# A change to a kernel

A Trainium2 kernel in raw Bass. Each change is traced through the code before it is run; then its result is given, and at the end why.

## The inputs

From the reference program:

~~~python
kernel_name = 'mk_dlrm_tower_d1_rec_r8_43e828'
~~~

The reference program's inputs, by name, type and shape:

~~~text
dense_ctx: float32 [512, 16]
ids: int32 [512, 39]
tbl_0: float32 [125000, 32]
tbl_1: float32 [1000, 32]
tbl_2: float32 [1250, 32]
tbl_3: float32 [12500, 32]
tbl_4: float32 [1250, 32]
tbl_5: float32 [12500, 32]
tbl_6: float32 [125000, 32]
tbl_7: float32 [1250, 32]
tbl_8: float32 [1250, 32]
tbl_9: float32 [12500, 32]
tbl_10: float32 [125000, 32]
tbl_11: float32 [125000, 32]
tbl_12: float32 [12500, 32]
tbl_13: float32 [1000, 32]
tbl_14: float32 [12500, 32]
tbl_15: float32 [125000, 32]
tbl_16: float32 [12500, 32]
tbl_17: float32 [12500, 32]
tbl_18: float32 [12500, 32]
tbl_19: float32 [1250, 32]
tbl_20: float32 [12500, 32]
tbl_21: float32 [12500, 32]
tbl_22: float32 [1250, 32]
tbl_23: float32 [125000, 32]
tbl_24: float32 [1000, 32]
tbl_25: float32 [12500, 32]
tbl_26: float32 [12500, 32]
tbl_27: float32 [1000, 32]
tbl_28: float32 [1000, 32]
tbl_29: float32 [12500, 32]
tbl_30: float32 [12500, 32]
tbl_31: float32 [1000, 32]
tbl_32: float32 [1000, 32]
tbl_33: float32 [1000, 32]
tbl_34: float32 [12500, 32]
tbl_35: float32 [1250, 32]
tbl_36: float32 [12500, 32]
tbl_37: float32 [12500, 32]
tbl_38: float32 [1250, 32]
W_top1: float32 [757, 512]
b_top1: float32 [512]
W_top2: float32 [512, 256]
b_top2: float32 [256]
W_top3: float32 [256, 1]
L0_rec_w: float32 [32, 741, 32]
~~~

## The kernel

This version passes the check below.

~~~python
import numpy as np
from contextlib import ExitStack
import concourse.bass as bass
import concourse.mybir as mybir
BATCH = 512
ITEMS = 39
DIM = 32
DENSE = 16
HIDDEN1 = 512
HIDDEN2 = 256
LANES = 128
QUAD = 4
BATCH_TILES = BATCH // LANES
BLOCKS = -(-ITEMS // QUAD)
LAST_BLOCK = BLOCKS - 1
LAST = ITEMS - 1
CHUNK_TILES = 16
STAGED = CHUNK_TILES // QUAD
WINDOW = 2 * DIM + QUAD
M1 = HIDDEN1 // LANES
M2 = HIDDEN2 // LANES
def pair_index(i, j):
    return i * (2 * ITEMS - i - 1) // 2 + j - i - 1
def mixed_of(n):
    return n // 2 if n < LAST_BLOCK else LAST_BLOCK // 2
def plan_tiles():
    lower_inside = [(3, {1: 1, 2: 2}), (0, {3: 3}), (1, {0: 0})]
    lower_mixed = (2, {0: 0, 1: 1})
    upper_inside = [(1, {0: 0, 3: 3}), (2, {1: 1}), (3, {2: 2})]
    upper_mixed = (0, {2: 2, 3: 3})
    def moved(n, one):
        return QUAD * n + one[0], {q: QUAD * n + i for q, i in one[1].items()}
    tiles = []
    for j in range(ITEMS):
        n = j // QUAD
        tiles += [(("block", b), [(j, {q: QUAD * b + q for q in range(QUAD)})]) for b in range(n)]
        if j % QUAD == QUAD - 1:
            upper = n % 2 or n == LAST_BLOCK - 1
            inside = upper_inside if upper else lower_inside
            tiles.append((("block", n), [moved(n, one) for one in inside]))
            if n % 2:
                tiles.append((("mixed", mixed_of(n)), [moved(n - 1, lower_mixed), moved(n, upper_mixed)]))
        elif j == LAST - 1:
            tiles.append((("mixed", mixed_of(n)), [moved(n, (1, {0: 0})), moved(n - 1, upper_mixed)]))
        elif j == LAST:
            tiles.append((("block", n), [moved(n, lower_mixed)]))
    return [t for k in range(0, len(tiles), 2) for t in sorted(tiles[k:k + 2], key=lambda t: factor_slot(t[0]))]
def factor_slot(factor):
    kind, k = factor
    return k if kind == "block" else BLOCKS + k % MIXED_SLOTS
MIXED_SLOTS = 2
MIXED = mixed_of(LAST_BLOCK) + 1
TILES = plan_tiles()
N_TILES = len(TILES)
PASSES = [(s, j, pairs) for s, (factor, passes) in enumerate(TILES) for j, pairs in passes]
UNITS = N_TILES // 2
ROUNDS = -(-N_TILES // QUAD)
W_CHUNKS = -(-len(PASSES) // CHUNK_TILES)
W_SLOTS = 2
CHUNK_ROUNDS = DIM // QUAD
Z_CHUNKS = -(-ROUNDS // CHUNK_ROUNDS)
Z_LAST_ROUND = [min(CHUNK_ROUNDS * (c + 1), ROUNDS) - 1 for c in range(Z_CHUNKS)]
DENSE_HALF = DENSE // 2
DENSE_ROW = DIM - DENSE_HALF
assert N_TILES % QUAD == 2 and QUAD * (ROUNDS - 1) <= DIM * (Z_CHUNKS - 1) + DENSE_ROW
PRODUCT_SLOTS = 4
SPLIT_SLOTS = 3
LOOKED_UP = 2 * QUAD
SHORT_ROWS = 1000
TABLE_CHUNKS = 8
CHUNK_ROWS = SHORT_ROWS // TABLE_CHUNKS
HALVES = 2
HALF_CHUNKS = TABLE_CHUNKS // HALVES
ONE_HOT_SLOTS = 4
LAST_LOOKED_UP = (LOOKED_UP - 2, LOOKED_UP - 1)
GATHERED_BLOCK = LOOKED_UP // QUAD
assert CHUNK_ROWS <= LANES and CHUNK_ROWS * TABLE_CHUNKS == SHORT_ROWS
assert {tuple(sorted((i, j))) for s, j, pairs in PASSES for i in pairs.values()} == {
    (i, j) for j in range(ITEMS) for i in range(j)}
def units_before(c):
    return PASSES[min(CHUNK_TILES * (c + 1), len(PASSES)) - 1][0] // 2 + 1
def z_place(s):
    r = s // QUAD
    return r // CHUNK_ROUNDS, s % QUAD, QUAD * (r % CHUNK_ROUNDS)
def first_round(wanted):
    return min(s for s, t in enumerate(TILES) if wanted(t)) // QUAD
LAST_MADE = ("block", GATHERED_BLOCK - 1)
def plan_turns():
    pairs = [(j, j + 1) for j in range(0, LAST - 2, 2)] + [(LAST - 2,), (LAST - 1,), (LAST,)]
    uses = []
    for pair in pairs:
        uses.append((first_round(lambda t: any(j in pair for j, _ in t[1])), ("items", pair)))
    for n in range(GATHERED_BLOCK, BLOCKS):
        uses.append((first_round(lambda t: t[0] == ("block", n) or t[0] == ("mixed", mixed_of(n)) and n * QUAD in
                                 [i - i % QUAD for _, p in t[1] for i in p.values()]), ("block", n)))
    ahead, turns, free = [], [None] * ROUNDS, ROUNDS - 1
    for use, turn in sorted(uses, reverse=True):
        r = min(use - (1 if use < 8 else 2), free)
        if r > 0:
            turns[r], free = turn, r - 1
        else:
            ahead.insert(0, turn)
    place = ahead.index(("items", LAST_LOOKED_UP))
    ahead[place:place] = [("block", n) for n in range(GATHERED_BLOCK - 1)]
    ahead.append(LAST_MADE)
    return ahead, turns
TURNS_AHEAD, TURNS = plan_turns()
assert TURNS[1][0] == "items"
TURN_ORDER = TURNS_AHEAD + [t for t in TURNS if t]
TURN_INDEX = {t: k for k, t in enumerate(TURN_ORDER)}
ITEM_TURN = {j: TURN_INDEX[t] for t in TURN_ORDER if t[0] == "items" for j in t[1]}
ITEM_PAIRS = [t[1] for t in TURN_ORDER if t[0] == "items"]
LAST_TURN_ROUND = max(r for r in range(ROUNDS) if TURNS[r])
IN_TURNING_BANK = [t for t in TURN_ORDER
                   if t != LAST_MADE and (t[0] == "block" or t[1][0] >= LOOKED_UP)]
GATHERED_PAIRS = [pair for pair in ITEM_PAIRS if pair[0] >= LOOKED_UP]
MIXED_UNIT = {t[0][1]: s // 2 for s, t in enumerate(TILES) if t[0][0] == "mixed"}
EARLY_CHUNKS = 2
def first_chunk(m):
    return EARLY_CHUNKS if m >= 2 else 0
def plan_fillers():
    def halves(m, c):
        return [(m, c, None)] if c in (0, first_chunk(m)) else [(m, c, half) for half in range(2)]
    fillers, queue = [None] * ROUNDS, []
    resume = 0
    waiting = [part for c in range(EARLY_CHUNKS, Z_CHUNKS - 1) for part in halves(2, c)]
    for r in range(ROUNDS):
        if r - 2 in Z_LAST_ROUND[:-1]:
            c = Z_LAST_ROUND.index(r - 2)
            queue += [part for m in ((2, 3) if c < EARLY_CHUNKS else (0, 1)) for part in halves(m, c)]
            if c == EARLY_CHUNKS - 1:
                queue += [part for done in range(EARLY_CHUNKS) for m in (0, 1) for part in halves(m, done)]
        if r > LAST_TURN_ROUND and not queue and r - 2 >= Z_LAST_ROUND[waiting[0][1]]:
            queue.append(waiting.pop(0))
        if queue and r >= resume and (not TURNS[r] or TURNS[r][0] == "items"):
            fillers[r] = queue.pop(0)
            if fillers[r] == (3, EARLY_CHUNKS - 1, 1):
                resume = r + 3
    return fillers, queue + waiting
FILLERS, UNFILLED = plan_fillers()
EARLY_ROUND = FILLERS.index((3, EARLY_CHUNKS - 1, 1))
W_CUT_HALVES = [4, 7, 12, 15]
W_HEADS_AHEAD = {0: (0, 1), 2: (2, 3)}
W_CUT_AHEAD = len(W_CUT_HALVES)
W_CUT_ROUND = {2 * (c - W_CUT_AHEAD) + 1: c for c in range(W_CUT_AHEAD, W_CHUNKS)}
def one_hot_index(pair, half, j):
    return HALVES * pair[0] + 2 * half + j - pair[0]
FIRST_PAIRS = sum(kind == "items" for kind, _ in TURNS_AHEAD)
def build(nc, order, dense_t, ids, short_ids, short_tables, table_rows, tables, w_tiles, w1, b1, w2, b2, w3,
          identity, summing, placing, selecting, out):
    f32 = mybir.dt.float32
    f32r = mybir.dt.float32r
    ALU = mybir.AluOpType
    ACT = mybir.ActivationFunctionType
    with ExitStack() as stack:
        def sbuf(name, shape, dtype=f32):
            return stack.enter_context(nc.sbuf_tensor(name, shape, dtype))
        def psum(name, shape):
            return stack.enter_context(nc.psum_tensor(name, shape, f32))
        def sem(name):
            return stack.enter_context(nc.semaphore(name))
        ids_sb = sbuf("ids_sb", [LANES, BATCH_TILES, ITEMS], mybir.dt.int32)
        identity_sb = sbuf("identity_sb", [LANES, LANES])
        identity_r = sbuf("identity_r", [LANES, LANES], f32r)
        summing_sb = sbuf("summing_sb", [LANES, WINDOW])
        placing_sb = sbuf("placing_sb", [DENSE, 2, DIM])
        dense_sb = sbuf("dense_sb", [DENSE, BATCH])
        selecting_sb = sbuf("selecting_sb", [2 * DIM, (2 * QUAD - 1) * DIM])
        selecting_r = sbuf("selecting_r", [2 * DIM, (2 * QUAD - 1) * DIM], f32r)
        table_rows_sb = sbuf("table_rows_sb", [CHUNK_ROWS, TABLE_CHUNKS])
        rows_sb = sbuf("rows_sb", [LANES, BLOCKS - GATHERED_BLOCK, BATCH_TILES, QUAD, DIM])
        split_sb = sbuf("split_sb", [LANES, SPLIT_SLOTS, BATCH_TILES, 2, 2, DIM], f32r)
        stack_sb = sbuf("stack_sb", [LANES, ITEMS, BATCH], f32r)
        factor_sb = sbuf("factor_sb", [LANES, BLOCKS + MIXED_SLOTS, BATCH])
        w_raw = sbuf("w_raw", [LANES, 2, STAGED * LANES])
        w_head = sbuf("w_head", [LANES, 2, STAGED * LANES], f32r)
        w_rest = sbuf("w_rest", [LANES, 2, STAGED * LANES], f32r)
        w_parts = nc.dram_tensor("w_parts", (2, W_CHUNKS, LANES, STAGED * LANES), f32).ap()
        w_sb = sbuf("w_sb", [LANES, W_SLOTS, CHUNK_TILES, LANES], f32r)
        product_sb = sbuf("product_sb", [LANES, PRODUCT_SLOTS, 2, BATCH])
        z_w1_sb = sbuf("z_w1_sb", [LANES, 2 * Z_CHUNKS, BATCH])
        z_sb = z_w1_sb[:, 0:Z_CHUNKS, :]
        w1_sb = z_w1_sb[:, Z_CHUNKS:2 * Z_CHUNKS, :]
        short_ids_sb = z_w1_sb[0:CHUNK_ROWS, 0:LOOKED_UP, :].bitcast(mybir.dt.int32)
        short_raw = z_w1_sb[0:CHUNK_ROWS, LOOKED_UP:LOOKED_UP + LOOKED_UP // 2, :].rearrange(
            "p s (k c d) -> p (s k) c d", k=2, c=TABLE_CHUNKS)
        short_split = stack_sb[0:CHUNK_ROWS, ITEMS - LOOKED_UP:ITEMS, :].rearrange(
            "p s (c k) -> p s c k", c=TABLE_CHUNKS)
        one_hot_at = ITEMS - LOOKED_UP - ONE_HOT_SLOTS * HALF_CHUNKS
        one_hot_sb = stack_sb[0:CHUNK_ROWS, one_hot_at:ITEMS - LOOKED_UP, :].rearrange(
            "p (s c) b -> p s c b", s=ONE_HOT_SLOTS)
        w2_sb = sbuf("w2_sb", [LANES, M1, HIDDEN2])
        w3_sb = sbuf("w3_sb", [LANES, M2])
        b1_sb = sbuf("b1_sb", [LANES, M1])
        b2_sb = sbuf("b2_sb", [LANES, M2])
        early_sb = sbuf("early_sb", [LANES, 2, BATCH])
        rows_flat = rows_sb[:].rearrange("p n t q d -> p (n t q d)")
        hidden1_sb = rows_flat[:, 0:M1 * BATCH].rearrange("p (m b) -> p m b", m=M1)
        hidden2_sb = rows_flat[:, M1 * BATCH:(M1 + M2) * BATCH].rearrange("p (m b) -> p m b", m=M2)
        y_sb = rows_flat[0:1, (M1 + M2) * BATCH:(M1 + M2 + 1) * BATCH]
        u_ps = psum("u_ps", [LANES, 4, BATCH])
        z_ps = psum("z_ps", [LANES, BATCH])
        turn_ps = psum("turn_ps", [LANES, BATCH])
        hidden_ps = psum("hidden_ps", [LANES, 2, BATCH])
        ending = 2 * ((UNITS - 1) % 2)
        free = 2 - ending
        hidden1_ps = [hidden_ps[:, 0, :], hidden_ps[:, 1, :], turn_ps[:], u_ps[:, free, :]]
        hidden2_ps = [u_ps[:, free + 1, :], u_ps[:, ending, :]]
        y_ps = u_ps[0:1, ending + 1, :]
        ids_loaded = sem("ids_loaded")
        constants_loaded = sem("constants_loaded")
        CONSTANT_LOADS = 3 * 16
        constants_rounded = sem("constants_rounded")
        table_rows_loaded = sem("table_rows_loaded")
        short_tables_loaded = [sem(f"short_tables_loaded_{p}") for p in range(2)]
        short_ids_loaded = [sem(f"short_ids_loaded_{p}") for p in range(LOOKED_UP // 2)]
        one_hots_made = sem("one_hots_made")
        one_hots_used = sem("one_hots_used")
        w1_loaded = sem("w1_loaded")
        tail_loaded = sem("tail_loaded")
        gathered = {j: sem(f"gathered_{j}") for j in range(LOOKED_UP, ITEMS)}
        heads_cut = sem("heads_cut")
        rests_cut = sem("rests_cut")
        turned = sem("turned")
        lifted = sem("lifted")
        mixed_made = sem("mixed_made")
        w_loaded = [sem(f"w_loaded_{s}") for s in range(2)]
        w_heads_cut = sem("w_heads_cut")
        w_rests_cut = sem("w_rests_cut")
        w_stored = [sem(f"w_stored_{s}") for s in range(2)]
        w_spread = [sem(f"w_spread_{s}") for s in range(W_SLOTS)]
        u_made = sem("u_made")
        multiplied = sem("multiplied")
        summed = sem("summed")
        z_kept = sem("z_kept")
        last_block_cleared = sem("last_block_cleared")
        early_made = sem("early_made")
        early_kept = sem("early_kept")
        hidden1_made = sem("hidden1_made")
        hidden1_summed = sem("hidden1_summed")
        hidden1_kept = sem("hidden1_kept")
        hidden2_made = sem("hidden2_made")
        hidden2_kept = sem("hidden2_kept")
        y_made = sem("y_made")
        y_kept = sem("y_kept")
        stored = sem("stored")
        TAIL_LOADS = 6 * 16
        block = stack.enter_context(nc.Block())
        def pair_rows(pair):
            q = pair[0] % QUAD
            return rows_sb[:, pair[0] // QUAD - GATHERED_BLOCK, :, q:q + len(pair), :]
        def looked_up(pair):
            return pair[0] < LOOKED_UP
        def block_ps(n):
            return hidden_ps[:, 0, :] if ("block", n) == LAST_MADE else turn_ps[:]
        def look_up_ps(j):
            return u_ps[0:2 * DIM, j % 4, :]
        def split_slot(pair):
            return split_sb[:, GATHERED_PAIRS.index(pair) % SPLIT_SLOTS, :, 0:len(pair)]
        @block.gpsimd
        def _(pool):
            pool.wait_ge(ids_loaded, 16)
            for j in range(LOOKED_UP, ITEMS):
                for t in range(BATCH_TILES):
                    pool.indirect_dma_start(
                        rows_sb[:, j // QUAD - GATHERED_BLOCK, t, j % QUAD, :], None, tables[j],
                        bass.IndirectOffsetOnAxis(ap=ids_sb[:, t, order[j]:order[j] + 1], axis=0),
                    ).then_inc(gathered[j], 16)
        @block.sync
        def _(sp):
            def load_short_ids(p):
                sp.dma_start(short_ids_sb[:, 2 * p:2 * p + 2, :],
                             short_ids[2 * p:2 * p + 2, :].partition_broadcast(CHUNK_ROWS)
                             ).then_inc(short_ids_loaded[p], 16)
            def load_short_tables(k, first, end):
                sp.dma_start(short_raw[:, first:end],
                             short_tables[first:end].rearrange("s (p c) d -> p s c d", c=TABLE_CHUNKS)
                             ).then_inc(short_tables_loaded[k], 16)
            sp.dma_start(ids_sb[:], ids.rearrange("(t p) f -> p t f", p=LANES)).then_inc(ids_loaded, 16)
            load_short_ids(0)
            sp.dma_start(table_rows_sb[:], table_rows).then_inc(table_rows_loaded, 16)
            load_short_tables(0, 0, 2)
            for c in range(2):
                sp.dma_start(w_raw[:, c, :], w_tiles[c]).then_inc(w_loaded[c], 16)
            load_short_ids(1)
            load_short_tables(1, 2, LOOKED_UP)
            for constant_sb, constant in ((identity_sb, identity), (selecting_sb, selecting), (summing_sb, summing)):
                sp.dma_start(constant_sb[:], constant).then_inc(constants_loaded, 16)
            for p in range(2, LOOKED_UP // 2):
                load_short_ids(p)
            def store_parts(c):
                sp.wait_ge(w_heads_cut, c + 1)
                sp.dma_start(w_parts[0, c], w_head[:, c % 2, :].bitcast(f32)).then_inc(w_stored[c % 2], 16)
                sp.wait_ge(w_rests_cut, c + 1)
                sp.dma_start(w_parts[1, c], w_rest[:, c % 2, :].bitcast(f32)).then_inc(w_stored[c % 2], 16)
                if c + 2 < W_CHUNKS:
                    sp.dma_start(w_raw[:, c % 2, :], w_tiles[c + 2]).then_inc(w_loaded[c % 2], 16)
            def spread(c):
                sp.wait_ge(w_stored[c % 2], 32 * (c // 2 + 1))
                if c >= W_SLOTS:
                    sp.wait_ge(u_made, units_before(c - W_SLOTS))
                for copy in range(QUAD):
                    sp.dma_start(
                        w_sb[DIM * copy:DIM * (copy + 1), c % W_SLOTS, :, :].bitcast(f32)
                        .rearrange("a (g t) m -> a g (t m)", g=QUAD),
                        w_parts[copy // 2, c].rearrange("(g a) m -> a g m", g=QUAD),
                    ).then_inc(w_spread[c % W_SLOTS], 16)
            for c in range(W_SLOTS):
                store_parts(c)
                spread(c)
            for c in range(W_SLOTS, W_CUT_AHEAD):
                store_parts(c)
            sp.dma_start(w2_sb[:], w2.rearrange("(m p) n -> p m n", p=LANES)).then_inc(tail_loaded, 16)
            sp.dma_start(w3_sb[:], w3).then_inc(tail_loaded, 16)
            sp.dma_start(b1_sb[:], b1).then_inc(tail_loaded, 16)
            sp.dma_start(b2_sb[:], b2).then_inc(tail_loaded, 16)
            sp.dma_start(dense_sb[:], dense_t).then_inc(tail_loaded, 16)
            sp.dma_start(placing_sb[:], placing).then_inc(tail_loaded, 16)
            sp.wait_ge(one_hots_made, LOOKED_UP * HALVES)
            sp.dma_start(w1_sb, w1.rearrange("c p n -> p c n")).then_inc(w1_loaded, 16)
            spread_round = {c: (units_before(c - W_SLOTS) - 1) // 2 for c in range(W_SLOTS, W_CHUNKS)}
            for r in range(ROUNDS):
                if r in W_CUT_ROUND:
                    store_parts(W_CUT_ROUND[r])
                for c in range(W_SLOTS, W_CHUNKS):
                    if spread_round[c] == r:
                        spread(c)
            sp.wait_ge(y_kept, 1)
            sp.dma_start(out, y_sb).then_inc(stored, 16)
            sp.wait_ge(stored, 16)
        @block.scalar
        def _(act):
            def cut_w_heads(c):
                act.wait_ge(w_loaded[c % 2], 16 * (c // 2 + 1))
                if c >= 2:
                    act.wait_ge(w_stored[c % 2], 32 * (c // 2))
                act.activation(w_head[:, c % 2, :], w_raw[:, c % 2, :], ACT.Copy).then_inc(w_heads_cut, 1)
            def cut_item_heads(turn):
                pair = turn[1]
                p = ITEM_PAIRS.index(pair)
                if looked_up(pair):
                    act.wait_ge(short_tables_loaded[min(pair[0], 1)], 16)
                    act.activation(short_split[:, pair[0]:pair[-1] + 1, :, 0:DIM],
                                   short_raw[:, pair[0]:pair[-1] + 1], ACT.Copy).then_inc(heads_cut, 1)
                    return
                g = GATHERED_PAIRS.index(pair)
                if g >= SPLIT_SLOTS:
                    act.wait_ge(turned, TURN_INDEX["items", GATHERED_PAIRS[g - SPLIT_SLOTS]] + 1)
                for j in pair:
                    act.wait_ge(gathered[j], 16 * BATCH_TILES)
                act.activation(split_slot(pair)[:, :, :, 0, :], pair_rows(pair), ACT.Copy).then_inc(heads_cut, 1)
            def lift(turn):
                kind, k = turn
                act.wait_ge(turned, TURN_INDEX[turn] + 1)
                if kind == "items" and looked_up(k):
                    for j in k:
                        for low in (0, 2 * DIM):
                            last = act.activation(stack_sb[low:low + 2 * DIM, j, :], look_up_ps(j), ACT.Copy)
                    last.then_inc(lifted, 1)
                elif kind == "items":
                    for i, j in enumerate(k):
                        for low in (0, 2 * DIM):
                            last = act.activation(stack_sb[low:low + 2 * DIM, j, :],
                                                  turn_ps[2 * DIM * i:2 * DIM * (i + 1), :], ACT.Copy)
                    last.then_inc(lifted, 1)
                elif k < LAST_BLOCK:
                    act.activation(factor_sb[:, k, :], block_ps(k), ACT.Copy).then_inc(lifted, 1)
                else:
                    act.activation(factor_sb[0:2 * DIM, k, :], turn_ps[0:2 * DIM, :],
                                   ACT.Copy).then_inc(lifted, 1)
            def mix(m):
                lower, upper = (2 * m, 2 * m + 1) if 2 * m + 1 < LAST_BLOCK else (LAST_BLOCK, 2 * m)
                act.wait_ge(lifted, max(TURN_INDEX["block", n] for n in (lower, upper)) + 1)
                if m >= MIXED_SLOTS:
                    act.wait_ge(multiplied, MIXED_UNIT[m - MIXED_SLOTS] + 1)
                for low, n in ((0, lower), (2 * DIM, upper)):
                    last = act.activation(factor_sb[low:low + 2 * DIM, factor_slot(("mixed", m)), :],
                                          factor_sb[low:low + 2 * DIM, n, :], ACT.Copy)
                last.then_inc(mixed_made, 1)
            def keep_z(c):
                act.wait_ge(summed, Z_LAST_ROUND[c] + 1)
                act.activation(z_sb[:, c, :], z_ps[:], ACT.Copy).then_inc(z_kept, 1)
            def lift_and_mix(turn):
                lift(turn)
                if turn[0] == "block" and turn[1] % 2:
                    mix(mixed_of(turn[1]))
            for pair in ITEM_PAIRS[:2]:
                cut_item_heads(("items", pair))
            for turn in TURNS_AHEAD:
                if turn[0] == "items":
                    p = ITEM_PAIRS.index(turn[1])
                    for c in W_HEADS_AHEAD.get(p, ()):
                        cut_w_heads(c)
                    if p == 0:
                        act.wait_ge(constants_loaded, CONSTANT_LOADS)
                        act.activation(identity_r[:], identity_sb[:], ACT.Copy).then_inc(constants_rounded, 1)
                        act.activation(selecting_r[:], selecting_sb[:], ACT.Copy).then_inc(constants_rounded, 1)
                    if p + 2 <= FIRST_PAIRS:
                        cut_item_heads(("items", ITEM_PAIRS[p + 2]))
                lift_and_mix(turn)
            for r in range(ROUNDS):
                if r + 1 in W_CUT_ROUND:
                    cut_w_heads(W_CUT_ROUND[r + 1])
                if 0 < r < ROUNDS - 1 and TURNS[r + 1] and TURNS[r + 1][0] == "items":
                    cut_item_heads(TURNS[r + 1])
                if TURNS[r]:
                    lift_and_mix(TURNS[r])
                if r - 1 in Z_LAST_ROUND:
                    keep_z(Z_LAST_ROUND.index(r - 1))
                if r - 1 == EARLY_ROUND:
                    act.wait_ge(early_made, 2)
                    act.activation(early_sb[:], hidden_ps[:], ACT.Copy).then_inc(early_kept, 1)
            keep_z(Z_CHUNKS - 1)
            act.wait_ge(tail_loaded, TAIL_LOADS)
            for m in range(M1):
                if m < 2:
                    act.wait_ge(hidden1_made, m + 1)
                    source = hidden1_ps[m]
                else:
                    act.wait_ge(hidden1_summed, m - 1)
                    source = hidden1_sb[:, m, :]
                act.activation(hidden1_sb[:, m, :], source, ACT.Relu,
                               bias=b1_sb[:, m:m + 1]).then_inc(hidden1_kept, 1)
            for m in range(M2):
                act.wait_ge(hidden2_made, m + 1)
                act.activation(hidden2_sb[:, m, :], hidden2_ps[m], ACT.Relu,
                               bias=b2_sb[:, m:m + 1]).then_inc(hidden2_kept, 1)
            act.wait_ge(y_made, 1)
            act.activation(y_sb, y_ps, ACT.Copy).then_inc(y_kept, 1)
        @block.vector
        def _(dve):
            dve.memset(factor_sb[2 * DIM:LANES, LAST_BLOCK, :], 0.0).then_inc(last_block_cleared, 1)
            def cut_w_rests(c):
                dve.wait_ge(w_heads_cut, c + 1)
                dve.tensor_tensor(w_rest[:, c % 2, :], w_raw[:, c % 2, :], w_head[:, c % 2, :].bitcast(f32),
                                  ALU.subtract).then_inc(w_rests_cut, 1)
            def cut_item_rests(turn):
                pair = turn[1]
                dve.wait_ge(heads_cut, ITEM_PAIRS.index(pair) + 1)
                if looked_up(pair):
                    part = short_split[:, pair[0]:pair[-1] + 1]
                    dve.tensor_tensor(part[:, :, :, DIM:2 * DIM], short_raw[:, pair[0]:pair[-1] + 1],
                                      part[:, :, :, 0:DIM].bitcast(f32), ALU.subtract).then_inc(rests_cut, 1)
                    return
                slot = split_slot(pair)
                dve.tensor_tensor(slot[:, :, :, 1, :], pair_rows(pair), slot[:, :, :, 0, :].bitcast(f32),
                                  ALU.subtract).then_inc(rests_cut, 1)
            def multiply(k):
                factors = [TILES[s][0] for s in (2 * k, 2 * k + 1)]
                low, high = (factor_slot(f) for f in factors)
                if low == high:
                    factor = factor_sb[:, low:low + 1, :].broadcast_to([LANES, 2, BATCH])
                else:
                    factor = factor_sb[:, low:high + 1:high - low, :]
                dve.wait_ge(u_made, k + 1)
                for f in factors:
                    if f[0] == "block":
                        dve.wait_ge(lifted, TURN_INDEX[f] + 1)
                    else:
                        dve.wait_ge(mixed_made, f[1] + 1)
                    if f == ("block", LAST_BLOCK):
                        dve.wait_ge(last_block_cleared, 1)
                if k >= PRODUCT_SLOTS:
                    dve.wait_ge(summed, (k - PRODUCT_SLOTS) // 2 + 1)
                half = 2 * (k % 2)
                dve.tensor_tensor(product_sb[:, k % PRODUCT_SLOTS, :, :], u_ps[:, half:half + 2, :],
                                  factor, ALU.mult).then_inc(multiplied, 1)
            def make_one_hots(j, half, n):
                before = n - ONE_HOT_SLOTS
                p, place = divmod(before, 2 * HALVES)
                if before >= 0 and place < 2 * HALVES - 1:
                    dve.wait_ge(one_hots_used, (2 * HALVES - 1) * p + place + 1)
                elif before >= 0:
                    dve.wait_ge(turned, TURN_INDEX["items", (2 * p, 2 * p + 1)] + 1)
                for k in range(HALF_CHUNKS):
                    c = HALF_CHUNKS * half + k
                    last = dve.tensor_scalar(one_hot_sb[:, n % ONE_HOT_SLOTS, k, :], short_ids_sb[:, j, :],
                                             table_rows_sb[:, c:c + 1], None, ALU.is_equal)
                last.then_inc(one_hots_made, 1)
            dve.wait_ge(table_rows_loaded, 16)
            for pair in ITEM_PAIRS[:FIRST_PAIRS]:
                if not looked_up(pair):
                    cut_item_rests(("items", pair))
                    continue
                dve.wait_ge(short_ids_loaded[pair[0] // 2], 16)
                for half in range(HALVES):
                    for j in pair:
                        n = one_hot_index(pair, half, j)
                        make_one_hots(j, half, n)
                        if n % (2 * HALVES) == 0:
                            cut_item_rests(("items", pair))
                        if n in W_CUT_HALVES:
                            cut_w_rests(W_CUT_HALVES.index(n))
            for r in range(ROUNDS):
                multiply(2 * r)
                if r + 1 < ROUNDS and TURNS[r + 1] and TURNS[r + 1][0] == "items":
                    cut_item_rests(TURNS[r + 1])
                if r in W_CUT_ROUND:
                    cut_w_rests(W_CUT_ROUND[r])
                if 2 * r + 1 < UNITS:
                    multiply(2 * r + 1)
            dve.wait_ge(early_kept, 1)
            for m in (2, 3):
                dve.wait_ge(hidden1_made, m + 1)
                dve.tensor_tensor(hidden1_sb[:, m, :], hidden1_ps[m], early_sb[:, m - 2, :],
                                  ALU.add).then_inc(hidden1_summed, 1)
        @block.tensor
        def _(pe):
            def turn(what):
                kind, k = what
                look_up = kind == "items" and looked_up(k)
                if look_up and k[0] >= 4:
                    pe.wait_ge(lifted, TURN_INDEX["items", (k[0] - 4, k[1] - 4)] + 1)
                elif what in IN_TURNING_BANK[1:]:
                    pe.wait_ge(lifted, TURN_INDEX[IN_TURNING_BANK[IN_TURNING_BANK.index(what) - 1]] + 1)
                if kind == "items" and looked_up(k):
                    pe.wait_ge(rests_cut, ITEM_PAIRS.index(k) + 1)
                    for half in range(HALVES):
                        if k == LAST_LOOKED_UP and half:
                            pe.wait_ge(lifted, TURN_INDEX["items", (LOOKED_UP - 4, LOOKED_UP - 3)] + 1)
                            contract(0)
                        for i, j in enumerate(k):
                            n = one_hot_index(k, half, j)
                            pe.wait_ge(one_hots_made, n + 1)
                            for m in range(HALF_CHUNKS):
                                c = HALF_CHUNKS * half + m
                                last = nc.tensor.matmul(
                                    look_up_ps(j),
                                    short_split[:, j, c, :],
                                    one_hot_sb[:, n % ONE_HOT_SLOTS, m, :],
                                    start=c == 0, stop=c == TABLE_CHUNKS - 1)
                            if (half, i) != (HALVES - 1, 1):
                                last.then_inc(one_hots_used, 1)
                elif kind == "items":
                    pe.wait_ge(rests_cut, ITEM_PAIRS.index(k) + 1)
                    for t in range(BATCH_TILES):
                        source = split_slot(k)[:, t]
                        last = nc.tensor.matmul(turn_ps[0:2 * DIM * len(k), LANES * t:LANES * (t + 1)],
                                                source.rearrange("p i h d -> p (i h d)"), identity_r[:],
                                                start=True, stop=True)
                elif k < GATHERED_BLOCK:
                    if k == 0:
                        pe.wait_ge(constants_loaded, CONSTANT_LOADS)
                        pe.wait_ge(constants_rounded, 2)
                    pe.wait_ge(lifted, max(ITEM_TURN[j] for j in range(QUAD * k, QUAD * (k + 1))) + 1)
                    for q in range(QUAD):
                        last = nc.tensor.matmul(block_ps(k), selecting_r[:, DIM * (QUAD - 1 - q):DIM * (2 * QUAD - 1 - q)],
                                                stack_sb[0:2 * DIM, QUAD * k + q, :],
                                                start=q == 0, stop=q == QUAD - 1)
                else:
                    items = QUAD if k < LAST_BLOCK else 2
                    for j in range(QUAD * k, QUAD * k + items):
                        pe.wait_ge(gathered[j], 16 * BATCH_TILES)
                    for t in range(BATCH_TILES):
                        last = nc.tensor.transpose(turn_ps[0:items * DIM, LANES * t:LANES * (t + 1)],
                                                   rows_sb[:, k - GATHERED_BLOCK, t, 0:items, :].rearrange("p q d -> p (q d)"),
                                                   identity_sb[:])
                last.then_inc(turned, 1)
            first_pass = [0]
            for _, passes in TILES:
                first_pass.append(first_pass[-1] + len(passes))
            def contract(k):
                if k >= 2:
                    pe.wait_ge(multiplied, k - 1)
                for s in (2 * k, 2 * k + 1):
                    passes = TILES[s][1]
                    for n, (j, _) in enumerate(passes):
                        c, slot = divmod(first_pass[s] + n, CHUNK_TILES)
                        if slot == 0:
                            pe.wait_ge(w_spread[c % W_SLOTS], 16 * QUAD * (c // W_SLOTS + 1))
                        pe.wait_ge(lifted, ITEM_TURN[j] + 1)
                        last = nc.tensor.matmul(u_ps[:, s % 4, :], w_sb[:, c % W_SLOTS, slot, :],
                                                stack_sb[:, j, :],
                                                start=n == 0, stop=n == len(passes) - 1)
                last.then_inc(u_made, 1)
            def place_dense():
                pe.wait_ge(tail_loaded, TAIL_LOADS)
                pe.wait_ge(z_kept, Z_CHUNKS - 1)
                for half in range(2):
                    group = QUAD - 2 + half
                    nc.tensor.matmul(z_ps[DIM * group:DIM * (group + 1), :], placing_sb[:, half, :], dense_sb[:],
                                     start=True, stop=False, tile_position=(0, DIM * group))
            def add_up(r):
                tiles = range(QUAD * r, min(QUAD * (r + 1), N_TILES))
                pe.wait_ge(multiplied, tiles[-1] // 2 + 1)
                for s in tiles:
                    chunk, group, row = z_place(s)
                    if row == 0 and chunk:
                        pe.wait_ge(z_kept, chunk)
                    dense = chunk == Z_CHUNKS - 1 and group >= QUAD - 2
                    last = nc.tensor.matmul(
                        z_ps[DIM * group:DIM * (group + 1), :],
                        summing_sb[:, DIM - row:2 * DIM - row],
                        product_sb[:, (s // 2) % PRODUCT_SLOTS, s % 2, :],
                        start=row == 0 and not dense, stop=s + QUAD >= N_TILES or z_place(s + QUAD)[0] > chunk,
                        tile_position=(0, DIM * group))
                last.then_inc(summed, 1)
            def layer1(m, c, half=None):
                batch = slice(0, BATCH) if half is None else slice(BATCH // 2 * half, BATCH // 2 * (half + 1))
                pe.wait_ge(w1_loaded, 16)
                pe.wait_ge(z_kept, c + 1)
                early = m >= 2 and c < EARLY_CHUNKS
                if m == 2 and not early:
                    pe.wait_ge(lifted, len(TURN_ORDER))
                if m < 2:
                    pe.wait_ge(early_kept, 1)
                bank = hidden_ps[:, m - 2, :] if early else hidden1_ps[m]
                stop = c == Z_CHUNKS - 1 or early and c == EARLY_CHUNKS - 1 and half == 1
                last = nc.tensor.matmul(bank[:, batch], w1_sb[:, c, LANES * m:LANES * (m + 1)], z_sb[:, c, batch],
                                        start=c == (0 if early else first_chunk(m)), stop=stop)
                if stop:
                    last.then_inc(early_made if early else hidden1_made, 1)
            for what in TURNS_AHEAD:
                if what == LAST_MADE:
                    pe.wait_ge(lifted, TURN_INDEX["items", LAST_LOOKED_UP] + 1)
                    contract(1)
                turn(what)
            for r in range(ROUNDS):
                if r:
                    contract(2 * r)
                if TURNS[r]:
                    turn(TURNS[r])
                if FILLERS[r]:
                    layer1(*FILLERS[r])
                if 0 < r < UNITS // 2:
                    contract(2 * r + 1)
                if r - 2 == Z_LAST_ROUND[-2]:
                    place_dense()
                if r:
                    add_up(r - 1)
            pe.wait_ge(multiplied, UNITS - 1)
            layer1(3, EARLY_CHUNKS)
            add_up(ROUNDS - 1)
            for m, c, half in UNFILLED:
                layer1(m, c, half)
            for c in range(EARLY_CHUNKS + 1, Z_CHUNKS - 1):
                layer1(3, c)
            for m in range(M1):
                layer1(m, Z_CHUNKS - 1)
            for m in range(M1):
                pe.wait_ge(hidden1_kept, m + 1)
                for n in range(M2):
                    last = nc.tensor.matmul(hidden2_ps[n], w2_sb[:, m, LANES * n:LANES * (n + 1)],
                                            hidden1_sb[:, m, :], start=m == 0, stop=m == M1 - 1)
                    if m == M1 - 1:
                        last.then_inc(hidden2_made, 1)
            for n in range(M2):
                pe.wait_ge(hidden2_kept, n + 1)
                last = nc.tensor.matmul(y_ps, w3_sb[:, n:n + 1], hidden2_sb[:, n, :],
                                        start=n == 0, stop=n == M2 - 1)
            last.then_inc(y_made, 1)
def pair_of(order, i, j):
    return pair_index(min(order[i], order[j]), max(order[i], order[j])), order[i] < order[j]
def lay_out_w(w, order):
    flat = np.zeros((DIM, W_CHUNKS * CHUNK_TILES, QUAD, DIM), w.dtype)
    for k, (s, j, pairs) in enumerate(PASSES):
        for q, i in pairs.items():
            index, earlier = pair_of(order, i, j)
            flat[:, k, q, :] = w[:, index, :] if earlier else w[:, index, :].T
    flat = flat.reshape(DIM, W_CHUNKS, QUAD, STAGED * LANES)
    return np.ascontiguousarray(flat.transpose(1, 2, 0, 3).reshape(W_CHUNKS, LANES, STAGED * LANES))
def lay_out_w1(w1, order):
    rows = np.zeros((Z_CHUNKS, LANES, HIDDEN1), w1.dtype)
    for s, j, pairs in PASSES:
        chunk, group, row = z_place(s)
        for q, i in pairs.items():
            rows[chunk, DIM * group + row + q] = w1[pair_of(order, i, j)[0]]
    for half in range(2):
        start = DIM * (QUAD - 2 + half) + DENSE_ROW
        rows[-1, start:start + DENSE_HALF] = w1[ITEMS * (ITEMS - 1) // 2 + DENSE_HALF * half:][:DENSE_HALF]
    return rows
def kernel(**inputs):
    import concourse.bacc as bacc
    from concourse.bass_utils import run_bass_kernel_spmd
    given = {k: np.asarray(v) for k, v in inputs.items()}
    order = sorted(range(ITEMS), key=lambda f: given[f"tbl_{f}"].shape[0])
    short = order[:LOOKED_UP]
    assert all(given[f"tbl_{f}"].shape[0] == SHORT_ROWS for f in short)
    selecting = np.zeros((2 * DIM, (2 * QUAD - 1) * DIM), np.float32)
    for part in range(2):
        selecting[DIM * part:DIM * (part + 1), DIM * (QUAD - 1):DIM * QUAD] = np.eye(DIM)
    summing = np.zeros((LANES, WINDOW), np.float32)
    for q in range(QUAD):
        summing[DIM * q:DIM * (q + 1), DIM + q] = 1.0
    placing = np.zeros((DENSE, 2, DIM), np.float32)
    for k in range(DENSE):
        placing[k, k // DENSE_HALF, DENSE_ROW + k % DENSE_HALF] = 1.0
    arrays = {
        "dense_t": np.ascontiguousarray(given["dense_ctx"].T),
        "ids": given["ids"],
        "short_ids": np.ascontiguousarray(given["ids"][:, short].T),
        "short_tables": np.stack([given[f"tbl_{f}"] for f in short]),
        "table_rows": np.arange(SHORT_ROWS, dtype=np.float32).reshape(CHUNK_ROWS, TABLE_CHUNKS),
        "w_tiles": lay_out_w(given["L0_rec_w"], order),
        "w1": lay_out_w1(given["W_top1"], order),
        "b1": np.ascontiguousarray(given["b_top1"].reshape(M1, LANES).T),
        "w2": given["W_top2"],
        "b2": np.ascontiguousarray(given["b_top2"].reshape(M2, LANES).T),
        "w3": np.ascontiguousarray(given["W_top3"].reshape(M2, LANES).T),
        "identity": np.eye(LANES, dtype=np.float32),
        "summing": summing,
        "placing": placing,
        "selecting": selecting,
    }
    arrays.update({f"tbl_{f}": given[f"tbl_{f}"] for f in order[LOOKED_UP:]})
    nc = bacc.Bacc("TRN2", target_bir_lowering=False, num_devices=1)
    aps = {name: nc.dram_tensor(f"in_{name}", a.shape, mybir.dt.from_np(a.dtype), kind="ExternalInput").ap()
           for name, a in arrays.items()}
    out = nc.dram_tensor("out_y", (1, BATCH), mybir.dt.float32, kind="ExternalOutput").ap()
    tables = {j: aps.pop(f"tbl_{order[j]}") for j in range(LOOKED_UP, ITEMS)}
    build(nc, order=order, tables=tables, out=out, **aps)
    run = run_bass_kernel_spmd(nc, [{f"in_{name}": a for name, a in arrays.items()}], core_ids=[0])
    return run.results[0]["out_y"].reshape(BATCH, 1)
~~~

## The check

Each version is built for the chip and then run in the instruction-level simulator with its race detector on. The run must end, and the outputs must be finite and agree with the reference within bounds. A version can fail by a data race, a semaphore race, a deadlock, NaN or inf, wrong values, a read of memory that it has not written, or a refusal by the build. The simulator fills memory that was never written with NaN and refuses most reads of bytes that still belong to an earlier tile.

## Change 1, to the kernel above

~~~diff
--- before.py
+++ after.py
@@ -223,6 +223,7 @@
         rests_cut = sem("rests_cut")
         turned = sem("turned")
         lifted = sem("lifted")
+        last_stack_made = sem("last_stack_made")
         mixed_made = sem("mixed_made")
         w_loaded = [sem(f"w_loaded_{s}") for s in range(2)]
         w_heads_cut = sem("w_heads_cut")
@@ -353,7 +354,7 @@
                 kind, k = turn
                 act.wait_ge(turned, TURN_INDEX[turn] + 1)
                 if kind == "items" and looked_up(k):
-                    for j in k:
+                    for j in k[:1] if k == LAST_LOOKED_UP else k:
                         for low in (0, 2 * DIM):
                             last = act.activation(stack_sb[low:low + 2 * DIM, j, :], look_up_ps(j), ACT.Copy)
                     last.then_inc(lifted, 1)
@@ -493,6 +494,12 @@
                             cut_w_rests(W_CUT_HALVES.index(n))
             for r in range(ROUNDS):
                 multiply(2 * r)
+                if r == 0:
+                    dve.wait_ge(turned, TURN_INDEX["items", LAST_LOOKED_UP] + 1)
+                    for low in (0, 2 * DIM):
+                        last = dve.tensor_copy(stack_sb[low:low + 2 * DIM, LOOKED_UP - 1, :],
+                                               look_up_ps(LOOKED_UP - 1))
+                    last.then_inc(last_stack_made, 1)
                 if r + 1 < ROUNDS and TURNS[r + 1] and TURNS[r + 1][0] == "items":
                     cut_item_rests(TURNS[r + 1])
                 if r in W_CUT_ROUND:
@@ -614,6 +621,7 @@
                 if what == LAST_MADE:
                     pe.wait_ge(lifted, TURN_INDEX["items", LAST_LOOKED_UP] + 1)
                     contract(1)
+                    pe.wait_ge(last_stack_made, 1)
                 turn(what)
             for r in range(ROUNDS):
                 if r:
~~~

### Trace

1. The hunks in order.
- A semaphore `last_stack_made` is added.
- In ACT's `lift`, `for j in k[:1] if k == LAST_LOOKED_UP else k` leaves item 6 only for the pair (6, 7). `lifted` still rises by 1.
- In DVE's round loop at r = 0, after `multiply(0)`, there is a wait on `turned` and two `tensor_copy` from `look_up_ps(7)` to `stack_sb[..., 7, :]`, then `last_stack_made` +1.
- On PE, `pe.wait_ge(last_stack_made, 1)` is placed after `contract(1)` and before the turn of block 1.

2. The constants. LOOKED_UP = 8, QUAD = 4, GATHERED_BLOCK = 2, LAST_LOOKED_UP = (6, 7), LAST_MADE = ("block", 1). `ahead[place:place]` puts block 0 in front of (6, 7), so the ahead order starts (0,1), (2,3), (4,5), block 0, (6,7), and ends with block 1. TURN_INDEX of (6,7) is 4, so DVE waits for `turned` >= 5. `lifted` reaches 5 when ACT has copied item 6.

3. Operands of the new copies. The source `u_ps[0:64, 3, :]` is fp32 PSUM and the destinations are partitions 0-63 and 64-127 of `stack_sb`, an f32r SBUF tensor. VectorE may read PSUM, and each copy has one PSUM input and no second SBUF input. Does item 7's place overlap another view? `short_split` starts at item 31 and `one_hot_sb` at 15, so place 7 is separate. This closes.

4. Who reads `stack_sb` item 7? The turn of block 1 reads items 4 to 7, and it follows `pe.wait_ge(last_stack_made, 1)`. Tiles in order: 0 is block 0 inside (items 3, 0, 1), 1 is item 4, 2 is item 5, 3 is item 6, 4 is item 7. `contract(0)` and `contract(1)` use tiles 0 to 3, hence no item 7. `contract(2)` onwards comes later on PE than the new wait. Every read of the destination is ordered. The increment is on the second copy; DVE's queue is FIFO, and both precede the signal.

5. Could the new wait deadlock? PE holds at `last_stack_made` after issuing `contract(1)`. DVE needs its prelude cuts (made before the round loop, depending on heads and earlier turns), then `multiply(0)`: `u_made` >= 1 from `contract(0)`, which sits inside the (6,7) turn, and block 0 lifted. Both factors of tiles 0 and 1 are block 0. The copy then needs `turned` >= 5, already signalled before PE reaches the wait. Nothing there waits on block 1, so no cycle appears.

6. Now the source. `look_up_ps(j)` is `u_ps[0:2 * DIM, j % 4, :]`, so item 6 is in bank 2 and item 7 in bank 3. `contract(k)` writes `u_ps[:, s % 4, :]`. `contract(0)` takes banks 0 and 1, guarded by the lift of (4,5). `contract(1)` takes tiles 2 and 3, hence banks 2 and 3, with `start=n == 0`, which overwrites.

7. What orders `contract(1)` after DVE's read of bank 3? Its line before is `pe.wait_ge(lifted, TURN_INDEX["items", LAST_LOOKED_UP] + 1)`, i.e. `lifted` >= 5. That used to mean both items had been copied out; now it covers only ACT's read of bank 2. Inside, `if k >= 2` skips the `multiplied` wait for k = 1; `w_spread` belongs to the sync queue; the `lifted` waits for items 5 and 6 ask at most 5. The new wait stands after `contract(1)`.

8. Could another route order them? PE turns between (6,7) and block 1, if any, wait on `rests_cut`, `gathered` or ACT's `lifted`. DVE's cuts for those pairs run in its prelude, before `multiply(0)` and the copy, so they prove nothing about the copy. From the other side, DVE's copy waits on `u_made` 1 and `turned` 5, neither of which follows `contract(1)`; it cannot be ordered after it either. The two are unordered.

9. Consequence: tile 3's matmul writes bank 3, all 128 partitions, while DVE may be reading partitions 0-63 of it. The Trainium skill's PSUM page says TensorE writing and VectorE reading one bank and quadrant together is a collision, which hardware does not arbitrate. If the matmul lands first, item 7's stack is tile 3's product instead.

10. Forecast: the fault is the missing order on bank 3 between `contract(1)` and DVE's copies, present on every schedule. Wrong values are only a possible sequel. The destination, the operands and the waits otherwise close. A data race should be reported first.

Verdict before the run: it fails with a data race (chance of passing: 3 in 100).

### Result

The version failed with a data race.

~~~text
PsumBankConflict: PSUM bank conflict (core 0): PE WRITE(u_ps) and the earlier DVE READ(u_ps) both use PSUM bank 3, partitions 0-31, and nothing orders them: the earlier instruction is DVE instruction #77 and engine PE is only synchronized with DVE instructions through #74.
Prior Instruction I-988 : DVE TensorCopy out=[dt.float32r@stack_sb_set+1281536:[[19968, 64], [1, 512]]] in=[dt.float32@u_ps_set+1536:[[2048, 64], [1, 512]]]  update:S[last_stack_made]++1
Current Instruction I-1619 :  PE Matmult wait:S[lifted]>=5 out=[dt.float32@u_ps_set+1536:[[2048, 128], [1, 512]]] in=[dt.float32r@stack_sb_set+3072:[[19968, 128], [1, 512]], dt.float32r@w_sb_set+640:[[4096, 128], [1, 128]]] start_tensor_calc=True stop_tensor_calc=True tile_size=(128, 128) tile_position=(0, 0)  update:S[u_made]++1
~~~

## Trying a fix

Step 7 found it: the PE Matmult with `S[lifted]>=5` is tile 3 in `contract(1)`, and DVE instruction #77 reads bank 3. PE is synchronized only through #74. The existing `last_stack_made` wait must precede `contract(1)`; the `lifted` wait must stay for bank 2.

~~~diff
--- before.py
+++ after.py
@@ -621,6 +621,6 @@
                 if what == LAST_MADE:
                     pe.wait_ge(lifted, TURN_INDEX["items", LAST_LOOKED_UP] + 1)
+                    pe.wait_ge(last_stack_made, 1)
                     contract(1)
-                    pe.wait_ge(last_stack_made, 1)
                 turn(what)
             for r in range(ROUNDS):
~~~

The signal sits on DVE's second copy, so bank 3 is read out before tile 3 overwrites it, and block 1's turn still follows. The new risk is a deadlock: DVE's copies need `turned` >= 5 and, through `multiply(0)`, `u_made` >= 1 and block 0 lifted. All come before `contract(1)`, and the prelude cuts need only earlier turns. Left open is the f32r rounding of DVE's copy, a small risk since DVE already writes f32r rests. Chance of passing: 93 in 100.

The patched version passed the check.

The run confirms that the moved wait removes the conflict and brings no deadlock, and that the outputs, the f32r rounding included, stay within bounds; the patched version was not run on a chip. The patch cures the fault. It gives up the overlap of `contract(1)` with `multiply(0)` and DVE's copies. The try says that the wait must precede `contract(1)`, but only tile 3 needs it: by the code, a wait inside `contract(1)`, ahead of tile 3, would be enough and would leave tile 2 in bank 2 free. That form was not run.

## Why change 1 failed

A wait on a counter covers only the work that precedes its increments. Before the change, ACT's `lift` of (6, 7) copied both items before its `lifted` increment, so PE's wait protected both banks.

A run on a chip could go wrong too, for instance if the two overlap in time. The PSUM page of the Trainium skill says a TensorE write and a VectorE read of one bank and quadrant at once collide, unarbitrated; change 1 was not run on a chip.

The trace in hindsight. The forecast was right. Step 7 decided it: of `lifted` >= 5 it says "now it covers only ACT's read of bank 2". Step 8 closed the other routes, and the message bears it out. Recounted: item 7 is bank 7 % 4 = 3, tile 3 is 3 % 4 = 3, and the matmul's input offset 3072 = 6 * 512 is item 6. Step 5's argument against a cycle also holds with the wait moved: the patched version passed. Step 9's product in item 7's stack remains a possible sequel that no run shows.

To carry over. When a read of a buffer, here a PSUM bank, moves to another engine, check every wait on the old engine's counter that freed that buffer: the next writer must be ordered after the new read, by a wait on the new reader's semaphore or by another route that follows the read, and the consumer of the copied data must be ordered after the copy.
